# Moving the completion wait for the expert-table scatters from the attention stage into the routed-expert stage, with the scatter's buffers and semaphore owned by the caller

A Trainium2 kernel in raw Bass, reviewed for correctness before it was run.

## The reference

~~~python
import numpy as np
import jax
import jax.numpy as jnp
def _softmax(x, axis=-1):
    return jax.nn.softmax(x, axis=axis)
def _gelu(x):
    return jax.nn.gelu(x, approximate=True)
def _silu(x):
    return jax.nn.silu(x)
def _sigmoid(x):
    return jax.nn.sigmoid(x)
def _layernorm(x, axis=-1, eps=1e-05):
    m = jnp.mean(x, axis=axis, keepdims=True)
    v = jnp.var(x, axis=axis, keepdims=True)
    return (x - m) / jnp.sqrt(v + eps)
def _scatter_add(tgt, idx, src, axis=0):
    return tgt.at[idx].add(src)
def _segment_sum(src, seg, n):
    return jax.ops.segment_sum(src, seg, n)
kernel_name = 'mk_audio_tower_d2_tok_audfeat512_r4_7dc85b'
def setup_inputs(seed: int=0):
    np.random.seed(seed)
    _w = jnp.asarray
    def _rec_inputs():
        import jax
        import jax.numpy as jnp
        _rk = jax.random.key(seed)
        x = -0.000125008 + 0.999885 * jax.random.normal(jax.random.fold_in(_rk, 1), (8, 64, 750), jnp.float32)
        return x
    x = _rec_inputs()
    def _L0_tok_setup():
        import jax, jax.numpy as jnp
        import numpy as np
        from jax import lax
        STRIDE = 1
        PADDING = 4
        key = jax.random.key(seed)
        k1, k2, k3 = jax.random.split(key, 3)
        B, C_IN, L = (32, 64, 1024)
        C_OUT, K = (128, 9)
        x = jax.random.normal(k1, (B, C_IN, L), dtype=jnp.float32)
        weight = jax.random.normal(k2, (C_OUT, C_IN, K), dtype=jnp.float32)
        bias = jax.random.normal(k3, (C_OUT,), dtype=jnp.float32)
        return {'x': x, 'weight': weight, 'bias': bias}
    _L0_tok_all = _L0_tok_setup()
    _L0_tok_in = {k: v for k, v in _L0_tok_all.items() if k in ('weight', 'bias')}
    del _L0_tok_all
    def _L0_attn_setup():
        import jax, jax.numpy as jnp
        import numpy as np
        B, S, D_MODEL, D_ATT = (4, 1024, 128, 64)
        EPS = 1e-05
        key = jax.random.key(seed)
        ks = jax.random.split(key, 10)
        s_in = 1.0 / np.sqrt(D_MODEL)
        return {'x': jax.random.normal(ks[0], (B, S, D_MODEL), jnp.float32), 'Wq': jax.random.uniform(ks[1], (D_MODEL, D_ATT), jnp.float32, -s_in, s_in), 'bq': jax.random.uniform(ks[2], (D_ATT,), jnp.float32, -s_in, s_in), 'Wk': jax.random.uniform(ks[3], (D_MODEL, D_ATT), jnp.float32, -s_in, s_in), 'bk': jax.random.uniform(ks[4], (D_ATT,), jnp.float32, -s_in, s_in), 'Wv': jax.random.uniform(ks[5], (D_MODEL, D_MODEL), jnp.float32, -s_in, s_in), 'bv': jax.random.uniform(ks[6], (D_MODEL,), jnp.float32, -s_in, s_in), 'gamma': jnp.ones((D_MODEL,), jnp.float32), 'beta': jnp.zeros((D_MODEL,), jnp.float32)}
    _L0_attn_all = _L0_attn_setup()
    _L0_attn_in = {k: v for k, v in _L0_attn_all.items() if k in ('Wq', 'bq', 'Wk', 'bk', 'Wv', 'bv', 'gamma', 'beta')}
    del _L0_attn_all
    def _L0_ffn_setup():
        import jax, jax.numpy as jnp
        import numpy as np
        B, T, D = (4, 2048, 128)
        E, F, CAP = (8, 512, 1024)
        key = jax.random.key(seed)
        ks = jax.random.split(key, 6)
        s = 0.02
        return {'x': jax.random.normal(ks[0], (B, T, D), dtype=jnp.float32), 'Wr': jax.random.normal(ks[1], (D, E), dtype=jnp.float32) * s, 'W1': jax.random.normal(ks[2], (E, D, F), dtype=jnp.float32) * s, 'b1': jax.random.normal(ks[3], (E, F), dtype=jnp.float32) * s, 'W2': jax.random.normal(ks[4], (E, F, D), dtype=jnp.float32) * s, 'b2': jax.random.normal(ks[5], (E, D), dtype=jnp.float32) * s}
    _L0_ffn_all = _L0_ffn_setup()
    _L0_ffn_in = {k: v for k, v in _L0_ffn_all.items() if k in ('Wr', 'W1', 'b1', 'W2', 'b2')}
    del _L0_ffn_all
    def _L1_attn_setup():
        import jax, jax.numpy as jnp
        import numpy as np
        EMBED_DIM = 128
        NUM_HEADS = 8
        HEAD_DIM = EMBED_DIM // NUM_HEADS
        SCALE = HEAD_DIM ** (-0.5)
        key = jax.random.key(seed)
        ks = jax.random.split(key, 9)
        B, S, D = (2, 1024, EMBED_DIM)
        init = 1.0 / np.sqrt(D)
        x = jax.random.normal(ks[0], (B, S, D), dtype=jnp.float32)
        Wq = jax.random.uniform(ks[1], (D, D), jnp.float32, -init, init)
        Wk = jax.random.uniform(ks[2], (D, D), jnp.float32, -init, init)
        Wv = jax.random.uniform(ks[3], (D, D), jnp.float32, -init, init)
        Wo = jax.random.uniform(ks[4], (D, D), jnp.float32, -init, init)
        bq = jax.random.uniform(ks[5], (D,), jnp.float32, -init, init)
        bk = jax.random.uniform(ks[6], (D,), jnp.float32, -init, init)
        bv = jax.random.uniform(ks[7], (D,), jnp.float32, -init, init)
        bo = jax.random.uniform(ks[8], (D,), jnp.float32, -init, init)
        return {'x': x, 'Wq': Wq, 'bq': bq, 'Wk': Wk, 'bk': bk, 'Wv': Wv, 'bv': bv, 'Wo': Wo, 'bo': bo}
    _L1_attn_all = _L1_attn_setup()
    _L1_attn_in = {k: v for k, v in _L1_attn_all.items() if k in ('Wq', 'bq', 'Wk', 'bk', 'Wv', 'bv', 'Wo', 'bo')}
    del _L1_attn_all
    def _L1_ffn_setup():
        import jax, jax.numpy as jnp
        import numpy as np
        B, S, D = (8, 1024, 128)
        H = 512
        O = 128
        E = 8
        TOP_K = 1
        key = jax.random.key(seed)
        ks = jax.random.split(key, 8)
        sc = 0.02
        return {'x': jax.random.normal(ks[0], (B, S, D), dtype=jnp.float32), 'Wr': jax.random.normal(ks[1], (D, E), dtype=jnp.float32) * sc, 'br': jnp.zeros((E,), dtype=jnp.float32), 'W1': jax.random.normal(ks[2], (E, D, H), dtype=jnp.float32) * sc, 'b1': jnp.zeros((E, H), dtype=jnp.float32), 'W2': jax.random.normal(ks[3], (E, H, O), dtype=jnp.float32) * sc, 'b2': jnp.zeros((E, O), dtype=jnp.float32)}
    _L1_ffn_all = _L1_ffn_setup()
    _L1_ffn_in = {k: v for k, v in _L1_ffn_all.items() if k in ('Wr', 'br', 'W1', 'b1', 'W2', 'b2')}
    del _L1_ffn_all
    return {'x': x, 'L0_tok_weight': _L0_tok_in['weight'], 'L0_tok_bias': _L0_tok_in['bias'], 'L0_attn_Wq': _L0_attn_in['Wq'], 'L0_attn_bq': _L0_attn_in['bq'], 'L0_attn_Wk': _L0_attn_in['Wk'], 'L0_attn_bk': _L0_attn_in['bk'], 'L0_attn_Wv': _L0_attn_in['Wv'], 'L0_attn_bv': _L0_attn_in['bv'], 'L0_attn_gamma': _L0_attn_in['gamma'], 'L0_attn_beta': _L0_attn_in['beta'], 'L0_ffn_Wr': _L0_ffn_in['Wr'], 'L0_ffn_W1': _L0_ffn_in['W1'], 'L0_ffn_b1': _L0_ffn_in['b1'], 'L0_ffn_W2': _L0_ffn_in['W2'], 'L0_ffn_b2': _L0_ffn_in['b2'], 'L1_attn_Wq': _L1_attn_in['Wq'], 'L1_attn_bq': _L1_attn_in['bq'], 'L1_attn_Wk': _L1_attn_in['Wk'], 'L1_attn_bk': _L1_attn_in['bk'], 'L1_attn_Wv': _L1_attn_in['Wv'], 'L1_attn_bv': _L1_attn_in['bv'], 'L1_attn_Wo': _L1_attn_in['Wo'], 'L1_attn_bo': _L1_attn_in['bo'], 'L1_ffn_Wr': _L1_ffn_in['Wr'], 'L1_ffn_br': _L1_ffn_in['br'], 'L1_ffn_W1': _L1_ffn_in['W1'], 'L1_ffn_b1': _L1_ffn_in['b1'], 'L1_ffn_W2': _L1_ffn_in['W2'], 'L1_ffn_b2': _L1_ffn_in['b2']}
def reference(x, L0_tok_weight, L0_tok_bias, L0_attn_Wq, L0_attn_bq, L0_attn_Wk, L0_attn_bk, L0_attn_Wv, L0_attn_bv, L0_attn_gamma, L0_attn_beta, L0_ffn_Wr, L0_ffn_W1, L0_ffn_b1, L0_ffn_W2, L0_ffn_b2, L1_attn_Wq, L1_attn_bq, L1_attn_Wk, L1_attn_bk, L1_attn_Wv, L1_attn_bv, L1_attn_Wo, L1_attn_bo, L1_ffn_Wr, L1_ffn_br, L1_ffn_W1, L1_ffn_b1, L1_ffn_W2, L1_ffn_b2):
    import jax
    import jax.numpy as jnp
    def _L0_tok_ref(x, weight, bias):
        import jax, jax.numpy as jnp
        import numpy as np
        from jax import lax
        STRIDE = 1
        PADDING = 4
        out = lax.conv_general_dilated(x, weight, window_strides=(STRIDE,), padding=[(PADDING, PADDING)], dimension_numbers=('NCH', 'OIH', 'NCH'))
        out = out + bias[None, :, None]
        return jnp.transpose(out, (0, 2, 1))
    def _L0_attn_ref(x, Wq, bq, Wk, bk, Wv, bv, gamma, beta):
        import jax, jax.numpy as jnp
        import numpy as np
        B, S, D_MODEL, D_ATT = (4, 1024, 128, 64)
        EPS = 1e-05
        q = jnp.einsum('bsd,de->bse', x, Wq) + bq
        k = jnp.einsum('bsd,de->bse', x, Wk) + bk
        v = jnp.einsum('bsd,de->bse', x, Wv) + bv
        scores = jnp.einsum('bqe,bke->bqk', q, k)
        seq = x.shape[1]
        causal = jnp.tril(jnp.ones((seq, seq), dtype=bool))
        scores = jnp.where(causal, scores, -jnp.inf)
        attn = jax.nn.softmax(scores, axis=-1)
        o = jnp.einsum('bqk,bkd->bqd', attn, v)
        y = x + o
        mu = jnp.mean(y, axis=-1, keepdims=True)
        var = jnp.mean(jnp.square(y - mu), axis=-1, keepdims=True)
        return (y - mu) * jax.lax.rsqrt(var + EPS) * gamma + beta
    def _L0_ffn_ref(x, Wr, W1, b1, W2, b2):
        import jax, jax.numpy as jnp
        import numpy as np
        B, T, D = (4, 2048, 128)
        E, F, CAP = (8, 512, 1024)
        Bb, Tt, Dd = x.shape
        N = Bb * Tt
        C = min(CAP, N)
        x_flat = x.reshape(N, Dd)
        logits = x_flat @ Wr
        probs = jax.nn.softmax(logits, axis=0)
        vals, idx = jax.lax.top_k(probs.T, C)
        selected = x_flat[idx]
        h = jax.nn.gelu(jnp.einsum('ecd,edf->ecf', selected, W1) + b1[:, None, :], approximate=False)
        out_e = jnp.einsum('ecf,efd->ecd', h, W2) + b2[:, None, :]
        weighted = vals[..., None] * out_e
        output = jnp.zeros_like(x_flat).at[idx.reshape(-1)].add(weighted.reshape(-1, Dd))
        return output.reshape(Bb, Tt, Dd)
    def _L1_attn_ref(x, Wq, bq, Wk, bk, Wv, bv, Wo, bo):
        import jax, jax.numpy as jnp
        import numpy as np
        EMBED_DIM = 128
        NUM_HEADS = 8
        HEAD_DIM = EMBED_DIM // NUM_HEADS
        SCALE = HEAD_DIM ** (-0.5)
        B, S, D = x.shape
        H, Hd = (NUM_HEADS, HEAD_DIM)
        q = (x @ Wq + bq).reshape(B, S, H, Hd).transpose(0, 2, 1, 3)
        k = (x @ Wk + bk).reshape(B, S, H, Hd).transpose(0, 2, 1, 3)
        v = (x @ Wv + bv).reshape(B, S, H, Hd).transpose(0, 2, 1, 3)
        attn = jax.nn.sigmoid(jnp.einsum('bhqd,bhkd->bhqk', q, k) * SCALE)
        out = jnp.einsum('bhqk,bhkd->bhqd', attn, v)
        out = out.transpose(0, 2, 1, 3).reshape(B, S, D)
        return out @ Wo + bo
    def _L1_ffn_ref(x, Wr, br, W1, b1, W2, b2):
        import jax, jax.numpy as jnp
        import numpy as np
        B, S, D = (8, 1024, 128)
        H = 512
        O = 128
        E = 8
        TOP_K = 1
        b, s, d = x.shape
        xf = x.reshape(-1, d)
        router_logits = xf @ Wr + br
        topk_logits, topk_idx = jax.lax.top_k(router_logits, TOP_K)
        topk_gates = jax.nn.softmax(topk_logits, axis=1)
        out = jnp.zeros((xf.shape[0], O), dtype=x.dtype)
        for k in range(TOP_K):
            idx_k = topk_idx[:, k]
            gate_k = topk_gates[:, k:k + 1]
            for e in range(E):
                h = jax.nn.relu(xf @ W1[e] + b1[e])
                oe = h @ W2[e] + b2[e]
                mask = (idx_k == e)[:, None]
                out = out + jnp.where(mask, gate_k * oe, 0.0)
        return out.reshape(b, s, O)
    h = _L0_tok_ref(x, L0_tok_weight, L0_tok_bias)
    h = h + _L0_attn_ref(_layernorm(h, axis=-1), L0_attn_Wq, L0_attn_bq, L0_attn_Wk, L0_attn_bk, L0_attn_Wv, L0_attn_bv, L0_attn_gamma, L0_attn_beta)
    h = h + _L0_ffn_ref(_layernorm(h, axis=-1), L0_ffn_Wr, L0_ffn_W1, L0_ffn_b1, L0_ffn_W2, L0_ffn_b2)
    h = h + _L1_attn_ref(_layernorm(h, axis=-1), L1_attn_Wq, L1_attn_bq, L1_attn_Wk, L1_attn_bk, L1_attn_Wv, L1_attn_bv, L1_attn_Wo, L1_attn_bo)
    h = h + _L1_ffn_ref(_layernorm(h, axis=-1), L1_ffn_Wr, L1_ffn_br, L1_ffn_W1, L1_ffn_b1, L1_ffn_W2, L1_ffn_b2)
    return h
_drawn_inputs = setup_inputs
def setup_inputs(seed=0):
    import zlib
    import numpy as np
    out = dict(_drawn_inputs(seed))
    spreads = {'L0_attn_gamma': (1.0, 0.6),
     'L0_attn_beta': (0.0, 0.493),
     'L1_ffn_br': (0.0, 0.8),
     'L1_ffn_b1': (0.0, 0.8),
     'L1_ffn_b2': (0.0, 2.0)}
    factors = {'L0_attn_Wq': 6.088,
     'L0_attn_bq': 8.0,
     'L0_attn_Wk': 5.829,
     'L0_attn_bk': 64.0,
     'L0_attn_Wv': 4.569,
     'L0_attn_bv': 5.208,
     'L0_ffn_Wr': 64.0,
     'L0_ffn_W1': 64.0,
     'L0_ffn_b1': 64.0,
     'L0_ffn_W2': 64.0,
     'L0_ffn_b2': 64.0,
     'L1_attn_bq': 7.438,
     'L1_attn_bk': 7.828,
     'L1_attn_bo': 8.0,
     'L1_ffn_Wr': 8.0,
     'L1_ffn_W1': 8.0,
     'L1_ffn_W2': 8.0}
    for name, (base, spread) in spreads.items():
        noise = np.random.default_rng([zlib.crc32(name.encode()), seed]).standard_normal(out[name].shape)
        drawn = base * np.exp(spread * noise) if base else spread * noise
        out[name] = jnp.asarray(drawn.astype(out[name].dtype))
    for name, factor in factors.items():
        out[name] = (out[name] * factor).astype(out[name].dtype)
    return out
~~~

## The kernel before

This version passed the check below.

Parts that the change does not touch are left out, as marked.

~~~python
from contextlib import ExitStack
import concourse.bass as bass
import concourse.mybir as mybir
import numpy as np
F32, BF16, FP16 = mybir.dt.float32, mybir.dt.bfloat16, mybir.dt.float16
I32 = mybir.dt.int32
ALU = mybir.AluOpType
ACT = mybir.ActivationFunctionType
AX = mybir.AxisListType
class Tensors:
    pass
BATCH, C_IN, SEQ = 8, 64, 750
D = 128
TAPS, PAD = 9, 4
TAP_PAIRS = (TAPS + 1) // 2
TILE = 125
TILES = SEQ // TILE
PAIRS = TILES // 2
HALF = SEQ // 2
TOKENS = BATCH * SEQ
ALL_TILES = BATCH * TILES
D_ATT = 64
LN_EPS = 1e-5
MASKED = -1e30
EXPERTS = 8
CAPACITY = 1024
CHUNKS = 16
REGION = 6144
ROW1 = 2 * D + 1
NO_TOKEN = 8191
MAX_TILES = TOKENS // 128 + EXPERTS
STEPS_OF_GROUP = 12
HEADS, HEAD_D = 8, 16
PARTS, SLOTS = 3, 6
ROW0 = D + EXPERTS
HIDDEN = 512
F_TILES = HIDDEN // 128
SLOT_TILES = CAPACITY // 128
SEARCH_BITS = 30
SEARCHES = SEARCH_BITS // 2
CHUNK_BITS, CAPACITY_BITS = CHUNKS.bit_length() - 1, CAPACITY.bit_length() - 1
def tile_layout(rows):
    return rows.rearrange("(i p) d -> p i d", p=TILE)
def constants(nc, ctx):
    T = Tensors()
    T.resid = ctx.enter_context(nc.sbuf_tensor("resid", [TILE, ALL_TILES, D], F32))
    T.ident = ctx.enter_context(nc.sbuf_tensor("ident", [128, 128], F32))
    T.ident16 = ctx.enter_context(nc.sbuf_tensor("ident16", [128, 128], BF16))
    T.minus_half = ctx.enter_context(nc.sbuf_tensor("minus_half", [128, 8], F32))
    T.expert_start = ctx.enter_context(nc.sbuf_tensor("expert_start", [128, 1], I32))
    T.partition = ctx.enter_context(nc.sbuf_tensor("partition", [128, 1], I32))
    T.chunk_of = ctx.enter_context(nc.sbuf_tensor("chunk_of", [128, 1], I32))
    T.start_of = ctx.enter_context(nc.sbuf_tensor("start_of", [128, EXPERTS], F32))
    T.steps = ctx.enter_context(nc.sbuf_tensor("steps", [128, HALF + 1], FP16))
    T.slot_row = ctx.enter_context(nc.sbuf_tensor("slot_row", [128, CAPACITY], F32))
    T.slot_col = ctx.enter_context(nc.sbuf_tensor("slot_col", [128, EXPERTS * SLOT_TILES], F32))
    T.blank = ctx.enter_context(nc.sbuf_tensor("blank", [128, ROW1], F32))
    T.ends = ctx.enter_context(nc.sbuf_tensor("ends", [1, EXPERTS], I32))
    T.zeros = ctx.enter_context(nc.sbuf_tensor("zeros", [128, 128], F32))
    return T
def prepare(nc, T):
    with ExitStack() as ctx:
        filled = ctx.enter_context(nc.semaphore("filled"))
        made = ctx.enter_context(nc.semaphore("identities_made"))
# ... lines 65 to 82 left out
def conv_and_causal_attention(nc, T, x, conv_w, conv_b, wq, bq, wk, bk, wv, bv, gamma, beta, wr,
                              h2_rows, x2_rows, logits_rows):
    with ExitStack() as ctx:
        def sb(name, shape, dt=F32):
            return ctx.enter_context(nc.sbuf_tensor(name, shape, dt))
        def sem(name):
            return ctx.enter_context(nc.semaphore(name))
        CONV_LOADS, LOADS = 3, 9
# ... lines 91 to 132 left out
        ps = ctx.enter_context(nc.psum_tensor("ps", [128, 8, 512], F32))
# ... lines 134 to 139 left out
        MAKES, CLOSES = 8, 5
# ... lines 141 to 164 left out
        block = ctx.enter_context(nc.Block())
        def wait(eng, semaphore, value):
            if not isinstance(value, int) or value > 0:
                eng.wait_ge(semaphore, value)
        def make_bank(n):
            return {1: ps_close, 5: ps[:, 3, :], 7: ps[:, 2, :]}.get(n, ps_make)
# ... lines 171 to 176 left out
        def _(sp):
# ... lines 178 to 183 left out
            for dst, src in ((w_qk[:, 0:D_ATT], wq), (w_qk[:, D_ATT:], wk), (w_v[:], wv),
                             (b_qk[0:D_ATT, :], bq.rearrange("(p a) -> p a", a=1)),
                             (b_qk[D_ATT:, :], bk.rearrange("(p a) -> p a", a=1)),
                             (b_v[:], bv.partition_broadcast(TILE)), (gam[:], gamma.partition_broadcast(TILE)),
                             (bet[:], beta.partition_broadcast(TILE)), (w_r[:], wr)):
                sp.dma_start(dst, src).then_inc(weights_loaded, 16)
            def step(b, has_make, has_attend, has_close):
# ... lines 191 to 214 left out
        def _(pe):
            def make(b, n):
# ... lines 217 to 220 left out
                if n < 3:
                    if n == 0:
                        pe.wait_ge(x_loaded, 32 * (b + 1))
                    for i in (2 * n, 2 * n + 1):
                        for m in range(TAP_PAIRS):
                            rows = 128 if m < TAP_PAIRS - 1 else C_IN
                            at = TILE * i + 2 * m
                            mm = pe.matmul(bank[0:TILE, D * (i % 2):D * (i % 2) + D], xpad[0:rows, at:at + TILE],
                                           w_conv[0:rows, m, :], start=(m == 0), stop=(m == TAP_PAIRS - 1))
                elif n < 6:
                    g = n - 3
# ... lines 232 to 238 left out
            def close(b, n):
# ... lines 240 to 244 left out
                else:
                    h = n - 3
                    mm = pe.matmul((ps_close, ps_make)[h][0:8, 0:HALF], w_r[:], x2T[:, h * HALF:(h + 1) * HALF], start=True, stop=True)
                mm.then_inc(close_done, 1)
            def project_v(b):
                wait(pe, probsT_ready, TILES * b)
                wait(pe, y_ready, TILES * b - 1)
                for i in range(TILES):
                    mm = pe.matmul(ps_v[:, i // 3, D * (i % 3):D * (i % 3) + D], xnT[:, i * TILE:(i + 1) * TILE], w_v[:],
                                   start=True, stop=True)
                mm.then_inc(v_done, 1)
# ... lines 256 to 434 left out
        def _(dve):
# ... lines 436 to 457 left out
            def project(b):
                dve.wait_ge(v_done, b + 1)
                wait(dve, pv_done, TILES * (b - 1))
                dve.tensor_tensor(v[:, bass.ds(b % 2, 1), :, :].rearrange("p a (s i) d -> p (a s) i d", s=2),
                                  ps_v.rearrange("p s (i d) -> p s i d", d=D),
                                  b_v[:, :].unsqueeze(1).unsqueeze(1).to_broadcast([TILE, 2, 3, D]), ALU.add).then_inc(v_ready, 1)
            def negmax(b, i):
                dve.wait_ge(scores_done, TILES * b + i + 1)
# ... lines 466 to 536 left out
def select_tokens(nc, T, logits_rows, x2_rows):
    with ExitStack() as ctx:
        def sb(name, shape, dt=F32):
            return ctx.enter_context(nc.sbuf_tensor(name, shape, dt))
        def sem(name):
            return ctx.enter_context(nc.semaphore(name))
# ... lines 543 to 554 left out
        step_back = sb("step_back", [128, 128])
        steps = sb("steps_of_search", [128, 3], I32)
        step_f = sb("step_f", [128, 1])
        found = sb("found", [128, 1], I32)
        trials = sb("trials", [128, 3], I32)
        reached = sb("p_reached", [128, 3])
        digit = sb("digit", [128, 1])
        digit_bits = sb("digit_bits", [128, 1], I32)
        counts16 = sb("counts16", [128, 3], FP16)
        above = sb("above", [128, HALF])
# ... lines 565 to 573 left out
        starts = sb("starts", [128, 1])
        slot_base = sb("slot_base", [128, EXPERTS], I32)
        slot_base_f = sb("slot_base_f", [128, EXPERTS])
        by_token = sb("by_token", [TILE, CHUNKS, 3, EXPERTS])
        TURN = 3
        ps = ctx.enter_context(nc.psum_tensor("p_ps", [128, 8, 512], F32))
# ... lines 580 to 724 left out
def experts_by_token_choice(nc, T, x2_rows, h2_rows, w1, b1, w2, b2):
    GROUP = 4
    GROUPS = EXPERTS * CAPACITY // (GROUP * 128)
    TURN = 4
    LOOK_AHEAD, GATHER_AHEAD = 2, 3
    with ExitStack() as ctx:
        def sb(name, shape, dt=F32):
            return ctx.enter_context(nc.sbuf_tensor(name, shape, dt))
        def sem(name):
            return ctx.enter_context(nc.semaphore(name))
        w1_sb = [sb(f"c_w1_{i}", [D, HIDDEN]) for i in range(2)]
        w2_sb = [sb(f"c_w2_{i}", [128, F_TILES, D]) for i in range(2)]
        b2_sb = [sb(f"c_b2_{i}", [128, D]) for i in range(2)]
        b1_sb = [sb(f"c_b1_{i}", [128, F_TILES]) for i in range(2)]
        reached = [sb(f"reached_{i}", [128, CAPACITY], FP16) for i in range(2)]
        junk = sb("c_junk", [128, HALF], BF16)
        count = sb("c_count", [128, 2])
        ids = sb("c_ids", [128, TURN, GROUP], I32)
        ids_out = sb("c_ids_out", [128, TURN, GROUP], I32)
        xs = sb("c_xs", [128, TURN, GROUP, ROW0])
        xsT = sb("c_xsT", [D, GROUP * 128])
# ... lines 746 to 748 left out
        ps = ctx.enter_context(nc.psum_tensor("c_ps", [128, 8, 512], F32))
# ... lines 750 to 761 left out
        block = ctx.enter_context(nc.Block())
        def wait(eng, semaphore, value):
            if not isinstance(value, int) or value > 0:
                eng.wait_ge(semaphore, value)
        def turns(eng, turn):
            turn(0, True, False)
# ... lines 768 to 771 left out
        def _(sp):
            def load(e, parity):
                e = bass.ds(e, 1)
                sp.dma_start(b1_sb[parity][:], b1[e].rearrange("a p f -> (a p) f")).then_inc(w_loaded[parity], 16)
                sp.dma_start(w1_sb[parity][:], w1[e].rearrange("a d f -> (a d) f")).then_inc(w_loaded[parity], 16)
                sp.dma_start(w2_sb[parity][:], w2[e].rearrange("a (f p) d -> p (a f) d", p=128)).then_inc(w_loaded[parity], 16)
                sp.dma_start(b2_sb[parity][:], b2[e, :].rearrange("a d -> (a d)").partition_broadcast(128)).then_inc(w_loaded[parity], 16)
            load(0, 0)
            load(1, 1)
# ... lines 781 to 785 left out
        def _(pool):
# ... lines 787 to 790 left out
            def gather(it, j):
                G = TURN * it + j
# ... lines 793 to 799 left out
            def scatter(it, j):
                G = TURN * it + j
# ... lines 802 to 823 left out
        def _(pe):
            def look(it, j, i):
                G = TURN * it + j
# ... lines 827 to 833 left out
            def turn_x(it, j):
                G = TURN * it + j
# ... lines 836 to 840 left out
            def hidden(it, j, f):
                G = TURN * it + j
# ... lines 843 to 846 left out
                wait(pe, h_ready, n - 1)
                pe.matmul(ps_h[:, f % 2, :], w1_sb[j // 2][:, 128 * f:128 * f + 128], xsT[:], start=True, stop=True)\
                    .then_inc(h_done, 1)
            def output(it, j):
                G = TURN * it + j
                pe.wait_ge(h_ready, F_TILES * (G + 1))
                wait(pe, y_read, G - 1)
                for i in range(GROUP):
                    for f in range(F_TILES):
                        mm = pe.matmul(ps_y[:, j % 2, 128 * i:128 * i + 128], hT[:, j % 2, f, 128 * i:128 * i + 128],
                                       w2_sb[j // 2][:, f, :], start=(f == 0), stop=(f == F_TILES - 1))
                mm.then_inc(y_done, 1)
            def turn(it, first, last):
# ... lines 860 to 876 left out
        def _(act):
# ... lines 878 to 880 left out
            def turn(it, first, last):
                for j in range(TURN):
                    G = TURN * it + j
# ... lines 884 to 894 left out
        def _(dve):
# ... lines 896 to 900 left out
            def find(it, j):
                G = TURN * it + j
# ... lines 903 to 912 left out
            def scale(it, j):
                G = TURN * it + j
# ... lines 915 to 922 left out
                                  ALU.mult).then_inc(y_scaled, 1)
            def turn(it, first, last):
                for j in range(TURN):
                    if not (last and j + LOOK_AHEAD >= TURN):
                        ahead = j + LOOK_AHEAD
                        find(it + ahead // TURN, ahead % TURN)
                    if not (first and j == 0):
                        scale(it - (j == 0), (j - 1) % TURN)
                    if j % 2 and not last:
                        reach(it + 1, j // 2)
            for j in range(LOOK_AHEAD):
                reach(0, j)
                find(0, j)
            turns(dve, turn)
            scale(GROUPS // TURN - 1, TURN - 1)
def sigmoid_attention(nc, T, h3_rows, w_q, b_q, w_k, b_k, w_v, b_v, w_o, b_o, w_r, b_r, split_q, split_k, moe_rows,
                      w1, w1_sb, w2, w2_sb):
    with ExitStack() as ctx:
        def sb(name, shape, dt=F32):
            return ctx.enter_context(nc.sbuf_tensor(name, shape, dt))
        def sem(name):
            return ctx.enter_context(nc.semaphore(name))
        STEPS = 2 * STEPS_OF_GROUP
        GROUP_HEADS = HEADS // 2
        WEIGHT_RING = 3
        CUT = 188
        MAKE_AT = (5, 6, 7, 8, 9, 10, 11, 12, 13)
        CLOSE_AT = (2, 3, 4, 6, 7, 8, 10, 12)
        SPLIT_AT = ((9, 10), (14, 15))
        MAKES, CLOSES = 9, 8
        LOADS = 10
        wq_sb, wk_sb, wv_sb = sb("d_w_q", [D, D]), sb("d_w_k", [D, D]), sb("d_w_v", [D, D])
        bq_sb, bk_sb = sb("d_b_q", [D, 1]), sb("d_b_k", [D, 1])
        bv_sb, bo_sb = sb("d_b_v", [TILE, D]), sb("d_b_o", [TILE, D])
        wo_sb = sb("d_w_o", [128, 2, D])
        wr_sb = sb("d_w_r", [D, 64])
        br_sb = sb("d_b_r", [TILE, EXPERTS])
        xn = sb("d_xn", [TILE, TILES, D])
        xnT = sb("d_xnT", [D, SEQ])
        qk = sb("d_qk", [D, 2, SEQ])
        rest = sb("d_rest", [D, SEQ])
        parts = sb("d_parts", [D, 2, PARTS, SEQ], BF16)
        qs = sb("d_qs", [HEAD_D * SLOTS, HEADS, SEQ], BF16)
        ks = sb("d_ks", [HEAD_D * SLOTS, HEADS, SEQ], BF16)
        v = sb("d_v", [TILE, TILES, D])
        v_wide = sb("d_v_wide", [TILE, TILES, HEADS, 32])
        weights = sb("d_weights", [TILE, WEIGHT_RING, GROUP_HEADS, HALF])
        ao = sb("d_ao", [128, 2, SEQ])
        hb = sb("d_hb", [TILE, TILES, D])
        rows = sb("d_rows", [TILE, TILES, ROW1])
        x4T = sb("d_x4T", [D, SEQ])
        st1, st2 = sb("d_st1", [TILE, TILES, 6]), sb("d_st2", [TILE, TILES, 6])
        mv1, mv2 = sb("d_mv1", [TILE, TILES, 2]), sb("d_mv2", [TILE, TILES, 2])
        ve1, ve2 = sb("d_ve1", [TILE, TILES]), sb("d_ve2", [TILE, TILES])
        rs1, rs2 = sb("d_rs1", [TILE, TILES]), sb("d_rs2", [TILE, TILES])
        logits = sb("d_logits", [TILE, TILES, EXPERTS])
        best = sb("d_best", [TILE, TILES])
        first = sb("d_first", [TILE, TILES, EXPERTS])
        backwards = sb("d_backwards", [TILE, EXPERTS])
        chosen = sb("d_chosen", [TILE, TILES, EXPERTS], BF16)
        filled = sb("d_filled", [128, TILES + 1, EXPERTS])
        place_f = sb("d_place_f", [TILE, TILES])
        place = sb("d_place", [TILE, TILES], I32)
        region_i = sb("d_region_i", [128, EXPERTS], I32)
        backwards_i = sb("d_backwards_i", [TILE, EXPERTS], I32)
        token_i = sb("d_token_i", [TILE, TILES], I32)
        earlier = sb("d_earlier", [TILE, TILE], BF16)
        ones = sb("d_ones", [TILE, 128], BF16)
        ps = ctx.enter_context(nc.psum_tensor("d_ps", [128, 8, 512], F32))
        ps_scores = [ps[0:TILE, 2 * u:2 * u + 2, 0:HALF] for u in range(2)]
        ps_ao = [ps[:, 4 + m, 0:HALF] for m in range(2)]
        ps_make, ps_close = ps[:, 6, :], ps[:, 7, :]
        loaded = sem("d_loaded")
        h3_first_loaded, h3_loaded = sem("d_h3_first_loaded"), sem("d_h3_loaded")
        experts_loaded = sem("d_experts_loaded")
        zeroed, consts = sem("d_zeroed"), sem("d_consts")
        ve1_done, rs1_done = sem("d_ve1_done"), sem("d_rs1_done")
        ve2_done, rs2_done = sem("d_ve2_done"), sem("d_rs2_done")
        xn_ready = sem("d_xn_ready")
        make_done, make_read = sem("d_make_done"), sem("d_make_read")
        close_done, close_read = sem("d_close_done"), sem("d_close_read")
        split_ready = sem("d_split_ready")
        split_stored = sem("d_split_stored")
        stack_loaded = [sem(f"d_stack_loaded_{g}") for g in range(2)]
        v_ready = sem("d_v_ready")
        scores_done, weights_ready = sem("d_scores_done"), sem("d_weights_ready")
        av_done, ao_ready = sem("d_av_done"), sem("d_ao_ready")
        hb_ready, h4_ready = sem("d_hb_ready"), sem("d_h4_ready")
        x4_ready, chosen_ready = sem("d_x4_ready"), sem("d_chosen_ready")
        place_ready, placed = sem("d_place_ready"), sem("d_placed")
        block = ctx.enter_context(nc.Block())
        def wait(eng, semaphore, value):
            if not isinstance(value, int) or value > 0:
                eng.wait_ge(semaphore, value)
        def make_bank(n, alone):
            return ps[:, 0, :] if alone and n % 2 else ps_make
        def sequences(eng, step, needs_residual=False):
            step(-1, True, False, False)
            if needs_residual:
                eng.wait_ge(h3_loaded, 16 * (BATCH - 1))
                eng.wait_ge(loaded, 16 * LOADS)
            step(0, True, True, False)
            step(1, True, True, True)
            with eng.Fori(2, BATCH - 1) as b:
                step(b, True, True, True)
# ... lines 1028 to 1030 left out
        def _(sp):
            for n in range(BATCH):
                sp.dma_start(T.resid[:, n * TILES:(n + 1) * TILES, :], tile_layout(h3_rows[n * SEQ:(n + 1) * SEQ, :]))\
                    .then_inc(h3_loaded if n else h3_first_loaded, 16)
                if n == 0:
                    sp.dma_start(wq_sb[:], w_q[:, :]).then_inc(loaded, 16)
                    sp.dma_start(wk_sb[:], w_k[:, :]).then_inc(loaded, 16)
                    sp.dma_start(wv_sb[:], w_v[:, :]).then_inc(loaded, 16)
                    sp.dma_start(bq_sb[:], b_q[:, :]).then_inc(loaded, 16)
                    sp.dma_start(bk_sb[:], b_k[:, :]).then_inc(loaded, 16)
                    sp.dma_start(bv_sb[:], b_v.partition_broadcast(TILE)).then_inc(loaded, 16)
                    sp.dma_start(bo_sb[:], b_o.partition_broadcast(TILE)).then_inc(loaded, 16)
                    sp.dma_start(br_sb[:], b_r.partition_broadcast(TILE)).then_inc(loaded, 16)
                    sp.wait_ge(zeroed, 3)
                    sp.dma_start(wo_sb[:], w_o[:, :, :]).then_inc(loaded, 16)
                    with nc.allow_non_contiguous_dma(reason="8 columns of 64"):
                        sp.dma_start(wr_sb[:, 0:EXPERTS], w_r[:, :]).then_inc(loaded, 16)
            def store_split(b):
                wait(sp, stack_loaded[0], 96 * b)
                wait(sp, stack_loaded[1], 96 * b)
                for n, to in enumerate((split_q, split_k)):
                    sp.wait_ge(split_ready, 2 * b + n + 1)
                    sp.dma_start(to.rearrange("s r t -> r s t"), parts[:, n]).then_inc(split_stored, 16)
            def load_stack(b, g):
                sp.wait_ge(split_stored, 32 * (b + 1))
                wait(sp, scores_done, 2 * (STEPS * (b - 1) + STEPS_OF_GROUP * (g + 1)))
                heads = slice(GROUP_HEADS * g, GROUP_HEADS * (g + 1))
                q_rows = split_q.rearrange("s (r h) t -> (s r) h t", h=HEADS)
                k_rows = split_k.rearrange("s (r h) t -> (s r) h t", h=HEADS)
                R = HEAD_D
                for at, n, k_from in ((0, 3, 0), (3, 2, 1), (5, 1, 2)):
# ... lines 1062 to 1069 left out
            step(-1, True, False, False)
            sp.dma_start(w1_sb[:].rearrange("p (e f) -> p e f", e=EXPERTS), w1.rearrange("e p f -> p e f"))\
                .then_inc(experts_loaded, 16)
            sp.dma_start(w2_sb[:].rearrange("p (e f d) -> p e f d", e=EXPERTS, f=F_TILES),
                         w2.rearrange("e (f p) d -> p e f d", p=128)).then_inc(experts_loaded, 16)
            step(0, True, True, False)
            step(1, True, True, True)
# ... lines 1077 to 1080 left out
        def _(pe):
# ... lines 1082 to 1096 left out
            def close(b, n):
# ... lines 1098 to 1104 left out
                elif n < 6:
                    pe.wait_ge(x4_ready, PAIRS * b + n - 2)
                    for i in (2 * n - 6, 2 * n - 5):
                        mm = pe.transpose(ps_close[:, 128 * (i % 2):128 * (i % 2) + TILE], rows[:, i, 0:D], T.ident[0:TILE, 0:TILE])
                elif n == 6:
                    for i in range(TILES):
# ... lines 1111 to 1184 left out
        def _(pool):
# ... lines 1186 to 1195 left out
            pool.wait_ge(zeroed, 5)
            pool.memset(T.blank[:, 2 * D:ROW1], float(NO_TOKEN)).then_inc(consts, 1)
            place_next = pool.alloc_register("place_next")
            pool.reg_mov(place_next, 1)
            def step(b, has_make, has_attend, has_close):
# ... lines 1201 to 1207 left out
                    pool.tensor_tensor(rs1[:], ve1[:], T.minus_half[0:TILE, 0:TILES], ALU.pow).then_inc(rs1_done, 1)
                if has_close:
                    c = b - 1
                    for g in range(PAIRS):
                        pool.wait_ge(ve2_done, PAIRS * c + g + 1)
                        pool.tensor_tensor(rs2[:, 2 * g:2 * g + 2], ve2[:, 2 * g:2 * g + 2],
                                           T.minus_half[0:TILE, 0:2], ALU.pow).then_inc(rs2_done, 1)
                    pool.wait_ge(place_ready, b if isinstance(b, int) and b == BATCH else place_next)
                    pool.reg_add(place_next, place_next, 1)
                    for i in range(TILES):
                        pool.indirect_dma_start(
                            out=moe_rows[:, :], out_offset=bass.IndirectOffsetOnAxis(ap=place[:, i:i + 1], axis=0),
                            in_=rows[:, i, :], in_offset=None,
                            bounds_check=EXPERTS * REGION - 1, oob_is_err=False).then_inc(placed, 16)
            sequences(pool, step, needs_residual=True)
            pool.wait_ge(placed, 16 * ALL_TILES)
        @block.vector
        def _(dve):
            def resid_tile(n):
                return T.resid[:, bass.ds(n, 1), :].rearrange("p a d -> p (a d)")
            def pair(ap, g):
                return ap[:, 2 * g:2 * g + 2]
            def make_stats(b):
                dve.drain()
                for t in range(TILES):
                    dve.bn_stats(st1[:, t, :], resid_tile(TILES * b + t))
                dve.drain()
                for t in range(TILES):
                    dve.bn_aggr(mv1[:, t, :], st1[:, t, :])
                dve.drain()
                dve.tensor_scalar(ve1[:], mv1[:, :, 1], LN_EPS, None, ALU.add).then_inc(ve1_done, 1)
# ... lines 1239 to 1284 left out
            def close(b, n):
                dve.wait_ge(close_done, CLOSES * b + n + 1)
                if n < 3:
                    if n == 0:
                        dve.wait_ge(hb_ready, b + 1)
                        wait(dve, placed, 16 * TILES * b)
                    dve.tensor_tensor(pair(rows, n)[:, :, D:2 * D], ps_close[0:TILE, 0:256].rearrange("p (i d) -> p i d", d=D),
                                      pair(hb, n), ALU.add).then_inc(close_read, 1)
                    dve.drain()
                    for t in (2 * n, 2 * n + 1):
                        stats = dve.bn_stats(st2[:, t, :], rows[:, t, D:2 * D])
                    stats.then_inc(h4_ready, 1)
                    dve.drain()
# ... lines 1298 to 1320 left out
                else:
# ... lines 1322 to 1330 left out
                    dve.tensor_copy(filled[:, 0, :], filled[:, TILES, :])
                    dve.tensor_scalar(rows[:, :, 2 * D], rows[:, :, 2 * D], float(SEQ), None, ALU.add)
                    dve.drain()
                    dve.tensor_reduce(place_f[:], first[:], AX.X, ALU.add)
                    dve.drain()
                    dve.tensor_copy(place[:], place_f[:]).then_inc(place_ready, 1)
            def close_norm(b, g):
                dve.wait_ge(rs2_done, PAIRS * b + g + 1)
                for t in (2 * g, 2 * g + 1):
                    norm = dve.tensor_scalar(rows[:, t, 0:D], rows[:, t, D:2 * D], mv2[:, t, 0:1], rs2[:, t:t + 1],
                                             ALU.subtract, ALU.mult)
                norm.then_inc(x4_ready, 1)
# ... lines 1343 to 1368 left out
                    if has_make:
                        for which in range(2):
                            for stage in range(2):
                                if s == (SPLIT_AT[which][stage] if has_attend else MAKE_AT[4 + 2 * which]):
                                    split(b + 1, which, stage)
            dve.wait_ge(consts, 5)
            dve.wait_ge(zeroed, 4)
            dve.wait_ge(h3_first_loaded, 16)
            dve.tensor_copy(filled[:, 0, :], region_i[:])
            dve.tensor_copy(backwards[:], backwards_i[:])
            dve.tensor_scalar(rows[:, :, 2 * D], token_i[:], 1.0, float(-SEQ), ALU.mult, ALU.add)
            sequences(dve, step, needs_residual=True)
            dve.drain()
            dve.tensor_copy(T.ends[:], filled[0:1, 0, :])
            dve.drain()
def experts_by_router(nc, T, moe_rows, w1_sb, w2_sb, b1, b2, out_rows):
    RING = 6
    TURNS = MAX_TILES // RING
    assert TURNS * RING == MAX_TILES
    with ExitStack() as ctx:
        def sb(name, shape, dt=F32):
            return ctx.enter_context(nc.sbuf_tensor(name, shape, dt))
        def sem(name):
            return ctx.enter_context(nc.semaphore(name))
        b1_sb = sb("e_b1", [128, EXPERTS * F_TILES])
        b2_sb = sb("e_b2", [128, EXPERTS * D])
        region_i = sb("e_region_i", [1, EXPERTS], I32)
        region = sb("e_region", [1, EXPERTS])
        tile_i = sb("e_tile_i", [1, MAX_TILES], I32)
        tile_f = sb("e_tile_f", [1, MAX_TILES])
        ends_f = sb("e_ends_f", [1, EXPERTS])
        tiles = sb("e_tiles", [1, EXPERTS])
        tiles_i = sb("e_tiles_i", [1, EXPERTS], I32)
        tiles_to = sb("e_tiles_to", [1, EXPERTS])
        nought = sb("e_nought", [1, EXPERTS])
# ... lines 1404 to 1407 left out
        row_f = sb("e_row_f", [1, MAX_TILES])
        expert_of = sb("e_expert_of", [1, MAX_TILES], I32)
        row_of = sb("e_row_of", [1, MAX_TILES], I32)
        rows = [sb(f"e_rows_{r}", [128, ROW1]) for r in range(RING)]
        xT = sb("e_xT", [D, 128])
        h = sb("e_h", [128, HIDDEN])
        hT = sb("e_hT", [128, F_TILES, 128])
        base = sb("e_base", [128, D])
        out = [sb(f"e_out_{r}", [128, D]) for r in range(RING)]
        token = [sb(f"e_token_{r}", [128, 1], I32) for r in range(RING)]
        ps = ctx.enter_context(nc.psum_tensor("e_ps", [128, 8, 512], F32))
        ps_x, ps_h = ps[:, 0, 0:128], ps[:, 1, :]
# ... lines 1420 to 1430 left out
        block = ctx.enter_context(nc.Block())
        def wait(eng, semaphore, value):
            if not isinstance(value, int) or value > 0:
                eng.wait_ge(semaphore, value)
        def turns(eng, turn):
            turn(0, True, False)
            with eng.Fori(1, TURNS - 1) as it:
                turn(it, False, False)
            turn(TURNS - 1, False, True)
        def expert(eng, j):
            return eng.value_load(expert_of[0:1, bass.ds(j, 1)], min_val=0, max_val=EXPERTS - 1)
        def store_blanks(eng, experts):
            for e in experts:
                at = eng.value_load(T.ends[0:1, e:e + 1], min_val=0, max_val=EXPERTS * REGION)
                eng.dma_start(moe_rows[bass.ds(at, 128), :], T.blank[:]).then_inc(blanks_stored, 16)
        @block.sync
        def _(sp):
            store_blanks(sp, range(0, EXPERTS, 2))
            sp.dma_start(moe_rows[EXPERTS * REGION:EXPERTS * REGION + 128, :], T.blank[:]).then_inc(blanks_stored, 16)
            sp.dma_start(b1_sb[:].rearrange("p (e f) -> p e f", f=F_TILES), b1.rearrange("e p f -> p e f")).then_inc(loaded, 16)
            sp.dma_start(b2_sb[:], b2.rearrange("e d -> (e d)").partition_broadcast(128)).then_inc(loaded, 16)
            sp.wait_ge(table_ready, 1)
            sp.wait_ge(blanks_stored, 16 * (EXPERTS + 1))
            def turn(it, first, last):
                for r in range(RING):
                    j = RING * it + r
                    at = sp.value_load(row_of[0:1, bass.ds(j, 1)], min_val=0, max_val=EXPERTS * REGION)
                    src = moe_rows[bass.ds(at, 128), :]
                    wait(sp, out_ready, j - RING + 1)
                    sp.dma_start(rows[r][:], src).then_inc(rows_loaded[r], 16)
            turns(sp, turn)
        @block.gpsimd
        def _(pool):
            pool.iota(region_i[:], pattern=[[REGION, EXPERTS]], base=0, channel_multiplier=0).then_inc(consts, 1)
            pool.iota(tile_i[:], pattern=[[1, MAX_TILES]], base=0, channel_multiplier=0).then_inc(consts, 1)
            pool.memset(nought[:], 0.0).then_inc(consts, 1)
            out_next = pool.alloc_register("out_next")
            pool.reg_mov(out_next, 1)
            def turn(it, first, last):
                for r in range(RING):
# ... lines 1471 to 1473 left out
                    pool.indirect_dma_start(
                        out=out_rows[:, :], out_offset=bass.IndirectOffsetOnAxis(ap=token[r][:], axis=0),
                        in_=out[r][:], in_offset=None, bounds_check=TOKENS - 1, oob_is_err=False).then_inc(stored[r], 16)
            turns(pool, turn)
# ... lines 1478 to 1480 left out
        def _(pe):
            def turn_x(it, r):
                pe.wait_ge(rows_loaded[r], 16 * (it + 1))
                pe.transpose(ps_x, rows[r][:, 0:D], T.ident[:]).then_inc(x_done, 1)
            def hidden(it, r, e):
                j = RING * it + r
                pe.wait_ge(x_ready, j + 1)
                pe.matmul(ps_h, xT[:], w1_sb[:, bass.ds(e * HIDDEN, HIDDEN)], start=True, stop=True).then_inc(h_done, 1)
            def turn_h(it, r):
                j = RING * it + r
# ... lines 1491 to 1494 left out
            def output(it, r, e):
# ... lines 1496 to 1499 left out
                for f in range(F_TILES):
                    mm = pe.matmul(ps_y[r % 2], hT[:, f, :], w2_sb[:, bass.ds(e * (F_TILES * D) + f * D, D)],
                                   start=(f == 0), stop=(f == F_TILES - 1))
                mm.then_inc(y_done, 1)
# ... lines 1504 to 1540 left out
        def _(dve):
# ... lines 1542 to 1583 left out
            def finish(it, r, e):
                j = RING * it + r
                dve.drain()
                wait(dve, stored[r], 16 * it)
                dve.tensor_tensor(base[:], rows[r][:, D:2 * D], b2_sb[:, bass.ds(e * D, D)], ALU.add)
                dve.tensor_copy(token[r][:], rows[r][:, 2 * D:ROW1])
                dve.drain()
                dve.wait_ge(y_done, j + 1)
# ... lines 1592 to 1600 left out
def build(nc, x, conv_w, conv_b, a0, f0, a1, f1, out_rows):
    def scratch(name, shape, dt=F32):
        return nc.dram_tensor(name, shape, dt, kind="Internal").ap()
    x2_rows = scratch("x2_rows", [TOKENS, ROW0])
    residual_rows = scratch("residual_rows", [TOKENS, D])
    logits_rows = scratch("logits_rows", [EXPERTS, TOKENS])
    split_q = scratch("split_q", [PARTS, D, SEQ], BF16)
    split_k = scratch("split_k", [PARTS, D, SEQ], BF16)
    moe_rows = scratch("moe_rows", [EXPERTS * REGION + 128, ROW1])
    with ExitStack() as ctx:
        T = constants(nc, ctx)
        prepare(nc, T)
        conv_and_causal_attention(nc, T, x, conv_w, conv_b, a0["Wq"], a0["bq"], a0["Wk"], a0["bk"], a0["Wv"], a0["bv"],
                                  a0["gamma"], a0["beta"], f0["Wr"], residual_rows, x2_rows[:, 0:D], logits_rows)
        select_tokens(nc, T, logits_rows, x2_rows)
        experts_by_token_choice(nc, T, x2_rows, residual_rows, f0["W1"], f0["b1"], f0["W2"], f0["b2"])
        w1_sb = ctx.enter_context(nc.sbuf_tensor("experts_w1", [D, EXPERTS * HIDDEN], F32))
        w2_sb = ctx.enter_context(nc.sbuf_tensor("experts_w2", [128, EXPERTS * F_TILES * D], F32))
        sigmoid_attention(nc, T, residual_rows, a1["Wq"], a1["bq"], a1["Wk"], a1["bk"], a1["Wv"], a1["bv"],
                          a1["Wo"], a1["bo"], f1["Wr"], f1["br"], split_q, split_k, moe_rows,
                          f1["W1"], w1_sb, f1["W2"], w2_sb)
        experts_by_router(nc, T, moe_rows, w1_sb, w2_sb, f1["b1"], f1["b2"], out_rows)
def by_head_dimension(w):
    return np.ascontiguousarray(w.reshape(-1, HEADS, HEAD_D).transpose(0, 2, 1).reshape(-1, D))
def hidden_on_partitions(b):
    return np.ascontiguousarray(b.reshape(EXPERTS, F_TILES, 128).transpose(0, 2, 1))
def heads_apart(w):
    apart = np.zeros((4, 32, 2, D), w.dtype)
    apart[:, 0:HEAD_D] = w.reshape(2, 4, HEAD_D, D).transpose(1, 2, 0, 3)
    return apart.reshape(128, 2, D)
def kernel(**inputs):
    import concourse.bacc as bacc
    from concourse.bass_utils import run_bass_kernel_spmd
    inputs = {name: np.asarray(a) for name, a in inputs.items()}
    arrays = {"x": inputs["x"], "conv_b": inputs["L0_tok_bias"],
              "conv_w": np.ascontiguousarray(inputs["L0_tok_weight"].transpose(2, 1, 0).reshape(TAPS * C_IN, D))}
    for layer in ("L0_attn", "L0_ffn", "L1_attn", "L1_ffn"):
# ... lines 1638 to 1646 left out
    aps = {name: nc.dram_tensor(name, a.shape, mybir.dt.from_np(a.dtype), kind="ExternalInput").ap()
           for name, a in arrays.items()}
    out = nc.dram_tensor("out", [TOKENS, D], F32, kind="ExternalOutput").ap()
# ... lines 1650 to 1655 left out
~~~

## The change

The sigmoid-attention stage ends by scattering its token rows into the per-expert table `moe_rows`, and Pool used to hold the stage open until every scatter had landed. This version moves that wait into the next stage. The scatter's source rows, its index tile and its semaphore are allocated in `build`, so they outlive the attention stage. SP then waits for all scatters just before its first load from the table.

~~~diff
--- before.py
+++ after.py
@@ -934,10 +934,10 @@
                 reach(0, j)
                 find(0, j)
             turns(dve, turn)
             scale(GROUPS // TURN - 1, TURN - 1)
-def sigmoid_attention(nc, T, h3_rows, w_q, b_q, w_k, b_k, w_v, b_v, w_o, b_o, w_r, b_r, split_q, split_k, moe_rows,
-                      w1, w1_sb, w2, w2_sb):
+def sigmoid_attention(nc, T, h3_rows, w_q, b_q, w_k, b_k, w_v, b_v, w_o, b_o, w_r, b_r, split_q, split_k,
+                      moe_rows, rows, place, placed, w1, w1_sb, w2, w2_sb):
     with ExitStack() as ctx:
         def sb(name, shape, dt=F32):
             return ctx.enter_context(nc.sbuf_tensor(name, shape, dt))
         def sem(name):
@@ -968,9 +968,8 @@
         v_wide = sb("d_v_wide", [TILE, TILES, HEADS, 32])
         weights = sb("d_weights", [TILE, WEIGHT_RING, GROUP_HEADS, HALF])
         ao = sb("d_ao", [128, 2, SEQ])
         hb = sb("d_hb", [TILE, TILES, D])
-        rows = sb("d_rows", [TILE, TILES, ROW1])
         x4T = sb("d_x4T", [D, SEQ])
         st1, st2 = sb("d_st1", [TILE, TILES, 6]), sb("d_st2", [TILE, TILES, 6])
         mv1, mv2 = sb("d_mv1", [TILE, TILES, 2]), sb("d_mv2", [TILE, TILES, 2])
         ve1, ve2 = sb("d_ve1", [TILE, TILES]), sb("d_ve2", [TILE, TILES])
@@ -981,9 +980,8 @@
         backwards = sb("d_backwards", [TILE, EXPERTS])
         chosen = sb("d_chosen", [TILE, TILES, EXPERTS], BF16)
         filled = sb("d_filled", [128, TILES + 1, EXPERTS])
         place_f = sb("d_place_f", [TILE, TILES])
-        place = sb("d_place", [TILE, TILES], I32)
         region_i = sb("d_region_i", [128, EXPERTS], I32)
         backwards_i = sb("d_backwards_i", [TILE, EXPERTS], I32)
         token_i = sb("d_token_i", [TILE, TILES], I32)
         earlier = sb("d_earlier", [TILE, TILE], BF16)
@@ -1008,9 +1006,9 @@
         scores_done, weights_ready = sem("d_scores_done"), sem("d_weights_ready")
         av_done, ao_ready = sem("d_av_done"), sem("d_ao_ready")
         hb_ready, h4_ready = sem("d_hb_ready"), sem("d_h4_ready")
         x4_ready, chosen_ready = sem("d_x4_ready"), sem("d_chosen_ready")
-        place_ready, placed = sem("d_place_ready"), sem("d_placed")
+        place_ready = sem("d_place_ready")
         block = ctx.enter_context(nc.Block())
         def wait(eng, semaphore, value):
             if not isinstance(value, int) or value > 0:
                 eng.wait_ge(semaphore, value)
@@ -1219,9 +1217,8 @@
                             out=moe_rows[:, :], out_offset=bass.IndirectOffsetOnAxis(ap=place[:, i:i + 1], axis=0),
                             in_=rows[:, i, :], in_offset=None,
                             bounds_check=EXPERTS * REGION - 1, oob_is_err=False).then_inc(placed, 16)
             sequences(pool, step, needs_residual=True)
-            pool.wait_ge(placed, 16 * ALL_TILES)
         @block.vector
         def _(dve):
             def resid_tile(n):
                 return T.resid[:, bass.ds(n, 1), :].rearrange("p a d -> p (a d)")
@@ -1380,9 +1377,9 @@
             sequences(dve, step, needs_residual=True)
             dve.drain()
             dve.tensor_copy(T.ends[:], filled[0:1, 0, :])
             dve.drain()
-def experts_by_router(nc, T, moe_rows, w1_sb, w2_sb, b1, b2, out_rows):
+def experts_by_router(nc, T, moe_rows, placed, w1_sb, w2_sb, b1, b2, out_rows):
     RING = 6
     TURNS = MAX_TILES // RING
     assert TURNS * RING == MAX_TILES
     with ExitStack() as ctx:
@@ -1449,8 +1446,9 @@
             sp.dma_start(moe_rows[EXPERTS * REGION:EXPERTS * REGION + 128, :], T.blank[:]).then_inc(blanks_stored, 16)
             sp.dma_start(b1_sb[:].rearrange("p (e f) -> p e f", f=F_TILES), b1.rearrange("e p f -> p e f")).then_inc(loaded, 16)
             sp.dma_start(b2_sb[:], b2.rearrange("e d -> (e d)").partition_broadcast(128)).then_inc(loaded, 16)
             sp.wait_ge(table_ready, 1)
+            sp.wait_ge(placed, 16 * ALL_TILES)
             sp.wait_ge(blanks_stored, 16 * (EXPERTS + 1))
             def turn(it, first, last):
                 for r in range(RING):
                     j = RING * it + r
@@ -1615,12 +1613,15 @@
         select_tokens(nc, T, logits_rows, x2_rows)
         experts_by_token_choice(nc, T, x2_rows, residual_rows, f0["W1"], f0["b1"], f0["W2"], f0["b2"])
         w1_sb = ctx.enter_context(nc.sbuf_tensor("experts_w1", [D, EXPERTS * HIDDEN], F32))
         w2_sb = ctx.enter_context(nc.sbuf_tensor("experts_w2", [128, EXPERTS * F_TILES * D], F32))
+        rows = ctx.enter_context(nc.sbuf_tensor("table_rows", [TILE, TILES, ROW1], F32))
+        place = ctx.enter_context(nc.sbuf_tensor("table_place", [TILE, TILES], I32))
+        placed = ctx.enter_context(nc.semaphore("placed"))
         sigmoid_attention(nc, T, residual_rows, a1["Wq"], a1["bq"], a1["Wk"], a1["bk"], a1["Wv"], a1["bv"],
-                          a1["Wo"], a1["bo"], f1["Wr"], f1["br"], split_q, split_k, moe_rows,
-                          f1["W1"], w1_sb, f1["W2"], w2_sb)
-        experts_by_router(nc, T, moe_rows, w1_sb, w2_sb, f1["b1"], f1["b2"], out_rows)
+                          a1["Wo"], a1["bo"], f1["Wr"], f1["br"], split_q, split_k,
+                          moe_rows, rows, place, placed, f1["W1"], w1_sb, f1["W2"], w2_sb)
+        experts_by_router(nc, T, moe_rows, placed, w1_sb, w2_sb, f1["b1"], f1["b2"], out_rows)
 def by_head_dimension(w):
     return np.ascontiguousarray(w.reshape(-1, HEADS, HEAD_D).transpose(0, 2, 1).reshape(-1, D))
 def hidden_on_partitions(b):
     return np.ascontiguousarray(b.reshape(EXPERTS, F_TILES, 128).transpose(0, 2, 1))
~~~

## The check

The check is the build for the chip, then a run in the instruction-level simulator with its race detector on. The run must end, and the outputs must be finite and agree with the reference within bounds. The ways it can end:

A. it passes
B. a data race: two accesses to the same memory (SBUF, PSUM or DRAM) that nothing orders, a PSUM bank conflict among them
C. a semaphore race: a wait that different increments can meet, or an increment or clear that is not ordered with a wait and can change what the wait sees
D. deadlock or hang: instructions wait on each other for ever, whether the build finds the cycle, the simulator stops, or the run times out
E. NaN or inf turns up in an output or on the way
F. wrong values: finite, but they differ from the reference by more than the check allows
G. a read of memory that was never written or still holds another tile's data, or an access out of bounds
H. the build refuses the kernel: no space, an operand or instruction that the hardware rules do not allow, or a check of the builder such as low-precision accumulation
I. the chip stops the program with an error

## The review, before the run

**Scatter source and indices still in flight (SBUF).** Pool's section of `sigmoid_attention` now ends without an explicit wait for its last six indirect DMAs. They read `rows[:, i, :]` and `place[:, i:i + 1]`. Both now come from `build`'s context (`table_rows`, `table_place`), entered before the attention stage's own tensors. `experts_by_router` therefore allocates beside them, not over them. Its own `rows` is a separate list, `e_rows_{r}`. After the last `close`, nothing writes either buffer. Inside the stage, reuse is still guarded by `wait(dve, placed, 16 * TILES * b)`. Safe.

**Counts on `placed`.**
- Each closed sequence issues 6 scatters of +16, which is 96. Eight sequences give 768.
- SP waits for `16 * ALL_TILES` = 16 * 48 = 768, the full total, so no partial completion can satisfy it.
- DVE's wait for 96*b covers exactly the scatters of sequences 0 to b-1. Those of b cannot start before DVE raises `place_ready` for b, so later increments cannot fill that count.
- The semaphore is released only when `build`'s stack unwinds, after the router's block. No clear can meet an outstanding increment.

**DRAM table, reads.** All visible loads from `moe_rows` in the router are SP's `sp.dma_start(rows[r][:], src)`. They follow `table_ready`, `placed` and `blanks_stored` on the same engine. PE sees the data only through `rows_loaded[r]`. Ordered.

**DRAM table, writes against writes.** This place deserves the least trust. `store_blanks` runs before SP's new wait, and the blank stores and the last scatters go to the same DRAM tensor.
- By address they are disjoint. `T.ends` is copied from the final `filled`, so each expert's rows lie below `ends[e]`, and the blanks take `ends[e]` to `ends[e] + 127`.
- At worst an expert holds 6000 tokens, so the blanks end at offset 6127, inside `REGION` = 6144. They cannot reach the next expert's region.
- The static blank block starts at `EXPERTS * REGION`, past the scatter's bound `EXPERTS * REGION - 1`.

The remaining question is whether the detector uses real addresses, because the scatter declares `out=moe_rows[:, :]`. The version that passed already had six unwaited scatters with that same declared output. It also had several output scatters in flight to `out_rows[:, :]` on separate `stored[r]` semaphores. Dynamic blank stores were in flight together too, with wide declared bounds. A detector that took the whole declared range should have objected there, unless it exempts one queue's own DMAs. That exemption is the residual risk.

**Other state carried over.** `T.ends` is written by DVE and drained before the block closes. `T.blank` is filled long before. Neither depended on Pool's removed wait. The expert weights use `experts_loaded`, a different semaphore that the change does not touch.

**Deadlock.** `placed` is raised by DMAs already issued in the earlier block. Table construction on DVE does not depend on SP passing this wait. There is no cycle.

**Space.** In the attention stage the same bytes are only moved: `rows` is 6*257*4 = 6168 bytes per partition and `place` is 24. A rough total there is 165 KiB, under the roughly 208 KiB that the Trainium skill's SBUF page gives as usable. The router gains about 6 KiB and is far smaller. One more semaphore is live in the router, which is harmless.

**Names and arguments.** The new parameter order matches both calls. Removing the local `rows`, `place` and `placed` leaves the closures bound to the parameters. The new names collide with nothing visible.

**Initialisation and numerics.** `rows[:, :, 2 * D]` is still set before `sequences`, and the other columns are written in `close` and `close_norm` before each scatter. Shapes, dtypes and arithmetic are unchanged.

Chances: A 0.74, B 0.15, C 0.03, D 0.02, E 0.005, F 0.02, G 0.015, H 0.015, I 0.005.

Forecast: A.

## The result

The version passed the check.

## Which parts matter

Each of these was run through the same check:

- the change without its part at lines 985 to 1012 (from `place = sb("d_place", [TILE, TILES], I32)`) of the kernel before: deadlocked ("DeadlockException: Deadlock detected! / simulate(): machine quiescent with 10 timeline(s) still parked — deadlock: /   core 0 I-11618: parked on SemWait { wait: SyncWait { sync_type: semaphore, id: 215, ant_name: Some("e_hT_done"), wait_mode: sem_ge_imm, wait_value: Some(1), wait_reg: None }, receive_overhead_ns: 11 }")
- the change without its part at lines 1223 to 1223 (from `pool.wait_ge(placed, 16 * ALL_TILES)`) of the kernel before: passed the check

## Why

**Semaphore identity.** The scatters and the new wait must use one and the same semaphore. `build` creates it with `placed = ctx.enter_context(nc.semaphore("placed"))` and hands it to both stages. The attention stage drops its own by writing `place_ready = sem("d_place_ready")`.

One run shows what the small slip does. With the part at lines 985 to 1012 left out, the local `place` and `placed` shadow the parameters. Pool's scatters then raise `d_placed`, and by the code nothing ever raises the caller's `placed`.

In code order, the holder is SP at `sp.wait_ge(placed, 16 * ALL_TILES)`, before `turns(sp, turn)` in the router. The quoted waiter, on `e_hT_done` for the value 1, stands in lines left out. By the printed code, SP issues no row load, so `rows_loaded[r]` stays at 0 and PE's `turn_x` cannot pass its first wait. The `e_hT_done` waiter therefore waits for work that SP is holding back. The message prints one of ten parked timelines, so the rest of this chain is read from the code.

**Counts.** Each of the 8 closed sequences issues 6 scatters of +16, which makes 768. SP waits for 16 * 48 = 768, the full total. DVE's wait of 96 * b inside the attention stage is unchanged in form, and it now uses the caller's semaphore.

**Buffers still in flight.** Pool's explicit wait for the last scatters is gone from the attention stage. They read `rows` and `place`, which `build`'s context now owns, so `experts_by_router` allocates beside them. After the last `close`, nothing printed writes either buffer. Leaving `rows` or `place` local while Pool's wait is removed was not run alone; the run above also kept `place` local, but it ended in the deadlock.

**Table reads.** SP passes `table_ready`, `placed` and `blanks_stored` before its first load from `moe_rows`, all on one engine. Dropping the `placed` wait was not run.

**Table writes.** Blank stores go to the same table as the last scatters, with no wait for `placed` before them. Their addresses are disjoint. `T.ends` comes from the final `filled`, and even with all 6000 tokens in one expert the blanks end at offset 6127, inside `REGION` = 6144. The fixed blank block starts one row past the scatter bound `EXPERTS * REGION - 1`.

**Pool's removed wait.** With `pool.wait_ge(placed, 16 * ALL_TILES)` kept in the attention stage, the rest of the change also passed. SP's wait is then met by a count already reached. Removing Pool's wait is therefore not needed for the pass.

**Not settled.** No run isolates SP's new wait or the move of `rows`. No run shows whether the last scatters really were outstanding when the blanks were stored, nor whether the race detector compares resolved addresses or declared ranges. Any gain in time was not measured.

## On a chip

The pass leaves open whether the blank stores and the last scatters behave the same under a chip's DMA timing, and no chip run is shown. The Trainium skill's page on DMA says that only the full completion count means the data has landed, and the wait for 768 satisfies that.

## The review in hindsight

The forecast of A was right. The deciding steps were the count of 8 * 96 against 16 * 48, and the note that removing the locals "leaves the closures bound to the parameters". The left-out run, which kept the locals `place` and `placed`, deadlocked, so the result depends on this last point, though the review gave it one line and did not say that a shadowed `placed` would hang SP.

The largest doubt, 0.15 on B, rested on a detector that "exempts one queue's own DMAs". The printed code weakened that doubt. SP visibly stores four expert blanks and one fixed block, yet waits for `16 * (EXPERTS + 1)`, the count of nine stores. The other four must come from another engine's lines, so blank stores with wide declared bounds were probably already in flight from two engines in the version that passed. Any ordering in the left-out lines could not be ruled out, so keeping some doubt was fair.

## What to carry to other kernels

When a completion wait moves into a later stage, check that the increments and the wait name the same semaphore object. A local of the same name left in the earlier stage sends the increments elsewhere, and the run with that part left out deadlocked. Move ownership of every source and index buffer that the transfers still read, and count the wait to the full total, since only the full count of a DMA semaphore shows that the data has landed. Keeping the earlier wait as well also passed here, so this move could have been made in two steps; where the second step lets the next stage's accesses run beside the transfers, those need their own check.
